# Staging of the scaled output rows in the expert down phase: new buffer for the first three output quarters, and the waits on both sides of it

A Trainium2 kernel in raw Bass, reviewed for correctness before it was run.

## The reference

~~~python
import numpy as np
import jax
import jax.numpy as jnp
def _softmax(x, axis=-1):
    return jax.nn.softmax(x, axis=axis)
def _gelu(x):
    return jax.nn.gelu(x, approximate=True)
def _silu(x):
    return jax.nn.silu(x)
def _sigmoid(x):
    return jax.nn.sigmoid(x)
def _layernorm(x, axis=-1, eps=1e-05):
    m = jnp.mean(x, axis=axis, keepdims=True)
    v = jnp.var(x, axis=axis, keepdims=True)
    return (x - m) / jnp.sqrt(v + eps)
def _scatter_add(tgt, idx, src, axis=0):
    return tgt.at[idx].add(src)
def _segment_sum(src, seg, n):
    return jax.ops.segment_sum(src, seg, n)
kernel_name = 'mk_xattn_ffn_d1_seqx_r2_4556ac'
def setup_inputs(seed: int=0):
    np.random.seed(seed)
    _w = jnp.asarray
    def _rec_inputs():
        import jax
        import jax.numpy as jnp
        _rk = jax.random.key(seed)
        x = -7.109e-05 + 0.9999 * jax.random.normal(jax.random.fold_in(_rk, 1), (4, 1024, 1024), jnp.float32)
        _lenS = 1024 - jax.random.randint(jax.random.fold_in(_rk, 7), (4,), 0, max(1, 1024 // 4) + 1, jnp.int32)
        _lenS2 = 1024 - jax.random.randint(jax.random.fold_in(_rk, 8), (4,), 0, max(1, 1024 // 4) + 1, jnp.int32)
        _ctx_512P = jax.random.normal(jax.random.fold_in(_rk, 11), (4, 16, 256), jnp.float32)
        _ctx_512c = jax.random.dirichlet(jax.random.fold_in(_rk, 511), 0.3 * jnp.ones((16,), jnp.float32), (4, 1024))
        _ctx_512t = jnp.einsum('bsk,bkd->bsd', _ctx_512c, _ctx_512P)
        _ctx_512t = _ctx_512t * jax.lax.rsqrt(jnp.mean(jnp.square(_ctx_512t)) + 1e-12) * 0.953939
        ctx_512 = 2.81802e-05 + 1.00001 * (_ctx_512t + 0.3 * jax.random.normal(jax.random.fold_in(_rk, 611), (4, 1024, 256), jnp.float32))
        return (x, ctx_512)
    x, ctx_512 = _rec_inputs()
    def _L0_xattn_setup():
        import jax, jax.numpy as jnp
        import numpy as np
        EPS = 1e-06
        IMAGE_DIMS = 1024
        key = jax.random.key(seed)
        k1, k2, k3 = jax.random.split(key, 3)
        B, I, J, D = (16, 1024, 1024, 256)
        p = jax.random.normal(k1, (B, I, J), dtype=jnp.float32)
        k_v = jax.random.normal(k2, (B, J, D), dtype=jnp.float32)
        W_k = jax.random.normal(k3, (D, D), dtype=jnp.float32) * (1.0 / np.sqrt(D))
        b_k = jnp.zeros((D,), dtype=jnp.float32)
        ln_gamma = jnp.ones((J,), dtype=jnp.float32)
        ln_beta = jnp.zeros((J,), dtype=jnp.float32)
        return {'p': p, 'k_v': k_v, 'W_k': W_k, 'b_k': b_k, 'ln_gamma': ln_gamma, 'ln_beta': ln_beta}
    _L0_xattn_all = _L0_xattn_setup()
    _L0_xattn_in = {k: v for k, v in _L0_xattn_all.items() if k in ('W_k', 'b_k', 'ln_gamma', 'ln_beta')}
    del _L0_xattn_all
    def _L0_ffn_setup():
        import jax, jax.numpy as jnp
        import numpy as np
        E = 8
        TOP_K = 2
        D = 1024
        M = 3584
        B, S = (2, 1024)
        key = jax.random.key(seed)
        kx, kg, k1, k2, k3 = jax.random.split(key, 5)
        x = jax.random.normal(kx, (B, S, D), dtype=jnp.float32)
        gate_w = jax.random.normal(kg, (D, E), dtype=jnp.float32) / np.sqrt(D)
        w1 = jax.random.normal(k1, (E, D, M), dtype=jnp.float32) / np.sqrt(D)
        w2 = jax.random.normal(k2, (E, M, D), dtype=jnp.float32) / np.sqrt(M)
        w3 = jax.random.normal(k3, (E, D, M), dtype=jnp.float32) / np.sqrt(D)
        return {'x': x, 'gate_w': gate_w, 'w1': w1, 'w2': w2, 'w3': w3}
    _L0_ffn_all = _L0_ffn_setup()
    _L0_ffn_in = {k: v for k, v in _L0_ffn_all.items() if k in ('gate_w', 'w1', 'w2', 'w3')}
    del _L0_ffn_all
    return {'x': x, 'ctx_512': ctx_512, 'L0_xattn_W_k': _L0_xattn_in['W_k'], 'L0_xattn_b_k': _L0_xattn_in['b_k'], 'L0_xattn_ln_gamma': _L0_xattn_in['ln_gamma'], 'L0_xattn_ln_beta': _L0_xattn_in['ln_beta'], 'L0_ffn_gate_w': _L0_ffn_in['gate_w'], 'L0_ffn_w1': _L0_ffn_in['w1'], 'L0_ffn_w2': _L0_ffn_in['w2'], 'L0_ffn_w3': _L0_ffn_in['w3']}
def reference(x, ctx_512, L0_xattn_W_k, L0_xattn_b_k, L0_xattn_ln_gamma, L0_xattn_ln_beta, L0_ffn_gate_w, L0_ffn_w1, L0_ffn_w2, L0_ffn_w3):
    import jax
    import jax.numpy as jnp
    def _L0_xattn_ref(p, k_v, W_k, b_k, ln_gamma, ln_beta):
        import jax, jax.numpy as jnp
        import numpy as np
        EPS = 1e-06
        IMAGE_DIMS = 1024
        kv = k_v @ W_k.T + b_k
        out = jnp.einsum('bij,bjd->bid', p, kv)
        scale = IMAGE_DIMS ** (-0.5)
        sim = jnp.einsum('bid,bjd->bij', out, kv) * scale
        mu = jnp.mean(sim, axis=-1, keepdims=True)
        var = jnp.var(sim, axis=-1, keepdims=True)
        sim = (sim - mu) * jax.lax.rsqrt(var + EPS) * ln_gamma + ln_beta
        attn = jax.nn.softmax(sim, axis=-1)
        return attn
    def _L0_ffn_ref(x, gate_w, w1, w2, w3):
        import jax, jax.numpy as jnp
        import numpy as np
        E = 8
        TOP_K = 2
        D = 1024
        M = 3584
        B, S = (2, 1024)
        b, s, d = x.shape
        x_flat = x.reshape(-1, d)
        router_logits = x_flat @ gate_w
        router_probs = jax.nn.softmax(router_logits, axis=-1)
        topk_w, topk_idx = jax.lax.top_k(router_probs, TOP_K)
        topk_w = topk_w / jnp.sum(topk_w, axis=-1, keepdims=True)
        idx_flat = topk_idx.reshape(-1)
        sort_idx = jnp.argsort(idx_flat)
        x_rep_sort = jnp.take(x_flat, sort_idx // TOP_K, axis=0)
        group_sizes = jnp.bincount(idx_flat, length=E).astype(jnp.int32)
        h = jax.lax.ragged_dot(x_rep_sort, w1, group_sizes)
        h = jax.nn.silu(h) * jax.lax.ragged_dot(x_rep_sort, w3, group_sizes)
        out_sort = jax.lax.ragged_dot(h, w2, group_sizes)
        inv_sort_idx = jnp.argsort(sort_idx)
        out_rep = jnp.take(out_sort, inv_sort_idx, axis=0).reshape(-1, TOP_K, d)
        out = jnp.einsum('tkd,tk->td', out_rep, topk_w)
        return out.reshape(b, s, d)
    x = x + _L0_xattn_ref(_layernorm(x, axis=-1), ctx_512, L0_xattn_W_k, L0_xattn_b_k, L0_xattn_ln_gamma, L0_xattn_ln_beta)
    x = x + _L0_ffn_ref(_layernorm(x, axis=-1), L0_ffn_gate_w, L0_ffn_w1, L0_ffn_w2, L0_ffn_w3)
    return x
_drawn_inputs = setup_inputs
def setup_inputs(seed=0):
    import zlib
    import numpy as np
    out = dict(_drawn_inputs(seed))
    spreads = {'L0_xattn_b_k': (0.0, 2.0),
     'L0_xattn_ln_gamma': (1.0, 0.6),
     'L0_xattn_ln_beta': (0.0, 2.0)}
    factors = {'ctx_512': 4.745, 'L0_xattn_W_k': 8.0}
    for name, (base, spread) in spreads.items():
        noise = np.random.default_rng([zlib.crc32(name.encode()), seed]).standard_normal(out[name].shape)
        drawn = base * np.exp(spread * noise) if base else spread * noise
        out[name] = jnp.asarray(drawn.astype(out[name].dtype))
    for name, factor in factors.items():
        out[name] = (out[name] * factor).astype(out[name].dtype)
    return out
~~~

## The kernel before

This version passed the check below.

Parts that the change does not touch are left out, as marked.

~~~python
import concourse.bass as bass
from concourse import mybir
from contextlib import ExitStack
F32 = mybir.dt.float32
F32R = mybir.dt.float32r
I32 = mybir.dt.int32
ALU = mybir.AluOpType
ACT = mybir.ActivationFunctionType
AX = mybir.AxisListType
P = 128
BATCH, SEQ, D = 4, 1024, 1024
CD = 256
E, M = 8, 3584
T = BATCH * SEQ
KT = D // P
MT = M // P
BANK = 512
UNIT = 4
UNITS = SEQ // (UNIT * P)
BT = SEQ // P
LIST = T
NOROW = T
PADROW = E * LIST
TAB = PADROW + 2 * BT * P
HALF = 512
KH = KT // 2
EP = 7
PAIRS = MT // 2
UNITS2 = 2 * PAIRS
PRODUCTS = UNITS2 * EP
STEPS = EP * PAIRS
GROUPS = 1 + (PAIRS - 2) // 3
SHORT = 2
LATE = STEPS - 8
DEEP = 3
FORMS = 7
EVENTS = 2 * EP + 1
TICKS = 2 * PAIRS + 11
OUTS = {1: 0, 4: 1, 5: 2, 6: 3}
HALVES_OUT = ((0, 0), (1, 0), (1, 1), (0, 1))
TURNS = {0: 1, 2: 2, 3: 3}
BLOCK_IN = {0: 0, 1: 1, 3: 2, 4: 3}
TAIL_IN = 3
AFTER_SUM = {5: (0,), 6: (1,), 7: (2,), 8: (3,)}
AFTER_TAIL = 6
FRESH_AT = {9: 0, 10: 1, 11: 2, 12: 3}
AFTER_HI = {2: (0,), 3: (1,), 4: (2,), 8: (3,), 9: (4,), 10: (5,), 11: (6,)}
H_FORM = (0, 2, 4, 1, 5, 6, 3)
W_FORM = ((False, 0, 0), (False, 1, 0), (True, 0, 0), (True, 0, 1), (False, 1, 1), (True, 1, 1), (True, 1, 0))
SLOTS = 2 * T // (2 * HALF) + E - 1
META = 16
META_STEPS = 44
WIDTHS = (512, 528, 544)
COLS = WIDTHS[-1]
TAIL = COLS - 4 * P
N8_MOST = COLS // 8
RING = 3
# ... lines 58 to 68 left out
W_ENTRIES, H_ENTRIES = (1, 2, 6), (4, 5, 7)
FRESH_FREE = (0, 4, 0, 4, 8, 8, 8)
SUM_OF = {1: 0, 4: 1, 2: 2, 5: 3}
X_PARTS = ((0, 0, 0), (3, 1, 0), (5, 3, 0), (4, 0, 1), (1, 2, 2), (2, 3, 3), (6, 1, 4))
assert SLOTS < META
LN_EPS, SIM_EPS = 1e-5, 1e-6
SIM_SCALE = 1024 ** -0.5
# ... lines 76 to 89 left out
def attend_and_route(nc, x, ctx_in, W_k, b_k, gamma, beta, gate_w, x1_out, x2_rows, table, meta, first_weights):
    with ExitStack() as st:
        def sb(name, shape, dt=F32):
            return st.enter_context(nc.sbuf_tensor(name, shape, dt))
        def sem(name):
            return st.enter_context(nc.semaphore(name))
# ... lines 96 to 161 left out
        ring = st.enter_context(nc.psum_tensor("ring", [P, RING, BANK], F32))
        simp = st.enter_context(nc.psum_tensor("simp", [P, 2, D], F32))
        rout = st.enter_context(nc.psum_tensor("rout", [P, BANK], F32))
# ... lines 165 to 481 left out
        def _(dve):
            V = nc.vector
# ... lines 484 to 659 left out
UNIT_STEPS = [("sim", 0, 2), ("scores", 0, 0), ("exp", 0, 0), ("choices", 0, 0), ("ranks", 0, 0), ("scores", 0, 1),
# ... lines 661 to 691 left out
ROUTING = ("choices", "ranks", "places")
CONTEXT = ("ctxT", "kvT", "kv")
HEAD_ROUTED = [(what, 0 if what in ROUTING else later * UNIT + r)
               for what, later, r in UNIT_STEPS[:UNIT_STEPS.index(("places", 0, 0)) + 1] if what not in CONTEXT]
HEAD = [step for step in HEAD_ROUTED if step[0] not in ROUTING]
PROLOGUE = [("ctxT", 0), ("kvT", 0), ("xstats", 0), ("norm", 0), ("norm", 1), ("turn1", 0), ("turn1", 1), ("kv", 0),
            ("norm", 2), ("norm", 3), ("turn1", 2), ("turn1", 3), ("outA", 0), ("outB", 0), ("sim", 0), ("stats", 0),
            ("sim", 1), ("stats", 1)] + HEAD
BODY = {last: body_order(last) for last in (False, True)}
AFTER = {last: ring_after(BODY[last])[1] for last in (False, True)}
RING_PRE, AFTER_PRE = ring_after([("turn2", -1)] + PROLOGUE)
RING_B = ring_after(BODY[False])[0]
POOL_PRE = sum(what in ("xstats", "stats", "x1") for what, t in PROLOGUE)
POOL_STEPS = UNITS + 2 * BT
DV_PRE = sum(what in ("scores", "x1") for what, t in PROLOGUE)
DV_STEPS = 2 * BT + 1 + 3 + 5 + 1 + 5 + 2 + 2 + 1 + 4 + 1
def experts(nc, w1, w3, w2, out, x2_rows, table, meta, raw13, s_raw13):
    with ExitStack() as st:
        def sb(name, shape, dt=F32):
            return st.enter_context(nc.sbuf_tensor(name, shape, dt))
        def sem(name):
            return st.enter_context(nc.semaphore(name))
        hd = nc.dram_tensor("hd", [PAIRS, FORMS, P, COLS], F32, kind="Internal").ap()
        w2s = nc.dram_tensor("w2s", [PAIRS, 2, P, D], F32, kind="Internal").ap()
        xh = sb("xh", [P, EP, KH, COLS], F32R)
        xl = sb("xl", [P, EP, KH, COLS], F32R)
        wh = sb("wh", [P, EP * KH * P], F32R)
        wl = sb("wl", [P, EP * KH * P], F32R)
        sums = sb("sums", [P, 4, KH, P])
        sil = sb("sil", [P, 4, COLS])
        hid = sb("hid", [P, 4, COLS])
        part = sb("part", [P, 3 * COLS])
        xg_0 = sb("xg_0", [P, D])
        w2v = sb("w2v", [P, 2 * COLS])
        tiny = sb("tiny", [P, KT, 2 * TAIL])
        id_g = sb("id_g", [P, 10, 2], I32)
        id_t = sb("id_t", [2 * TAIL, 2], I32)
        id_s = sb("id_s", [P, 2, 10], I32)
        id_f = sb("id_f", [P, 10])
        nowhere = sb("nowhere", [P, 2], I32)
        wt_s = sb("wt_s", [P, 10])
        ident = sb("ident2", [P, P])
        ticks = sb("ticks", [P, 3])
        free_at_start = sb("free_at_start", [P, 16])
        flat13 = [r.rearrange("p k m -> p (k m)") for r in raw13]
        s1, u2, v = (part[:, i * COLS:(i + 1) * COLS] for i in range(3))
        xg = [xg_0[:, :], flat13[0][:, D:2 * D]]
        xg_t = part[0:2 * TAIL, 0:D]
        raw2 = [flat13[0][:, 0:HALF], flat13[0][:, HALF:2 * HALF], part[:, 2 * COLS:2 * COLS + HALF],
                xg_0[:, 0:HALF], xg_0[:, HALF:2 * HALF]]
        rawh = [flat13[1][:, i * COLS:(i + 1) * COLS] for i in range(DEEP)]
        rawh += [w2v[:, 0:COLS], w2v[:, COLS:2 * COLS], part[:, 0:COLS]]
        whole = [hid[:, d, :] for d in range(4)]
        other = [w2v[:, 0:COLS], w2v[:, COLS:2 * COLS], part[:, 0:COLS], part[:, COLS:2 * COLS]]
        stage = [w2v[:, 0:D], xg_0[:, :]]
        a11, a21, a12, a22 = (t[:, dh * HALF:(dh + 1) * HALF] for t in stage for dh in range(2))
        flat_sil = sil[:, :, :].rearrange("p a n -> p (a n)")
        flat_hid = hid[:, :, :].rearrange("p a n -> p (a n)")
        first_x = [[xg_0[:, :], part[:, 0:D]], [flat_sil[:, 0:D], flat_sil[:, D:2 * D]]]
        steady = [sums[:, q, :, :] for q in range(4)]
        first_q = [steady, [flat_hid[:, q * HALF:(q + 1) * HALF].rearrange("p (k c) -> p k c", k=KH)
                            for q in range(4)]]
        yT = sil
        yT_of = [sil[:, d, :] for d in range(4)]
        ys = [[t[:, j * HALF:(j + 1) * HALF] for j in range(4)] + [tiny[:, :, :].rearrange("p k c -> p (k c)")]
              for t in (flat_sil, flat_sil, flat_sil, flat_hid)]
        pair = [st.enter_context(nc.psum_tensor(f"pair{i}", [P, 2, BANK], F32)) for i in range(4)]
        b1, b4, b2, b5 = pair
        s_raw2 = [sem(f"s_raw2_{i}") for i in range(len(raw2))]
        s_rawh = [sem(f"s_rawh_{i}") for i in range(len(rawh))]
        s_w2ld = sem("s_w2ld")
        s_w2sum = sem("s_w2sum")
        s_w2st = sem("s_w2st")
        s_t = sem("s_t")
        s_sst = sem("s_sst")
        s_acc = [sem(f"s_acc{d}") for d in range(4)]
        s_yv = sem("s_yv")
        s_xv = sem("s_xv")
        s_sum = sem("s_sum")
        s_whi = sem("s_whi")
        s_wlo = sem("s_wlo")
        s_prod = sem("s_prod")
        s_s1 = sem("s_s1")
        s_u2 = sem("s_u2")
        s_v = sem("s_v")
        s_c11 = sem("s_c11")
        s_c22 = sem("s_c22")
        s_c12 = sem("s_c12")
        s_c21 = sem("s_c21")
        s_sil = sem("s_sil")
        s_hid = sem("s_hid")
        s_hst = sem("s_hst")
        s_w2hi = sem("s_w2hi")
        s_w2lo = sem("s_w2lo")
        s_hhi = sem("s_hhi")
        s_hlo = sem("s_hlo")
        s_down = sem("s_down")
        s_yt = sem("s_yt")
        s_sc = sem("s_sc")
        s_added = sem("s_added")
        s_ids = sem("s_ids")
        s_wt = sem("s_wt")
        s_idp = sem("s_idp")
        s_idz = sem("s_idz")
        s_xg = sem("s_xg")
        s_xgt = sem("s_xgt")
        s_xfirst = [sem(f"s_xfirst{i}") for i in range(5)]
        s_xt = sem("s_xt")
        s_tt = sem("s_tt")
        s_quad = sem("s_quad")
        s_tq = sem("s_tq")
        s_xhi = sem("s_xhi")
        s_xlo = sem("s_xlo")
        s_thi = sem("s_thi")
        s_tlo = sem("s_tlo")
        s_xsum = sem("s_xsum")
        s_tsum = sem("s_tsum")
        s_ident = sem("s_ident")
        s_clear = sem("s_clear")
        s_tick = sem("s_tick")
# ... lines 812 to 817 left out
        def weight_part(a, e):
            if e in SUM_OF:
                return sums[:, SUM_OF[e], :, :]
            mt, kh = {0: (0, 0), 3: (0, 1), 6: (1, 1)}[e]
            return raw13[a][:, kh * KH:(kh + 1) * KH, mt * P:(mt + 1) * P]
# ... lines 823 to 905 left out
        def _(act):
            def copy(out, in_):
                return nc.scalar.activation(out, in_, ACT.Copy)
            def silu(out, in_):
                return nc.scalar.activation(out, in_, ACT.Silu)
            def weight_hi(s, i, a, e, fresh=False, first=False):
                if first:
                    pass
                elif fresh:
                    act.wait_ge(s_down, s * (STEPS * 4) + FRESH_FREE[e])
                else:
# ... lines 917 to 924 left out
            def unit(s, i, a, cols, after):
                g = s * UNITS2 + i * 2 + a
                product_done(s, i, a, 0)
                act.wait_ge(s_v, g + 1)
                copy(in_sbuf(s1, cols), in_psum(b1, cols)).then_inc(s_s1, 1)
                for e in range(EP):
                    if e == 3 and a == 0:
                        product_done(s, i, a, 3)
                        act.wait_ge(s_c11, g + 1)
                        silu(in_sbuf(sil[:, 0], cols), in_psum(b1, cols)).then_inc(s_c11, 1)
                    if e == 5 and a == 0:
                        act.wait_ge(s_c22, g + 1)
                        silu(sil[:, 3, 0:cols], sil[:, 3, 0:cols]).then_inc(s_sil, 1)
                    if e == 6 and a == 0:
                        act.wait_ge(s_c12, g + 2)
                        silu(sil[:, 1, 0:cols], sil[:, 1, 0:cols]).then_inc(s_sil, 1)
                    after(e)
                if a == 0:
                    act.wait_ge(s_c21, g + 2)
                    silu(sil[:, 2, 0:cols], sil[:, 2, 0:cols]).then_inc(s_sil, 1)
            def down_free(s, t, entries):
                last = pair_before(t)
                if last is None:
                    act.wait_ge(s_prod, s * PRODUCTS + (UNITS2 - 1) * EP + entries + EP)
                else:
                    act.wait_ge(s_down, s * (STEPS * 4) + 4 * last + 4 + 8)
            def w2_hi(s, t):
                b, par = w2_buffer(t), pair_buffer(t)
                nth, per_slot = uses(w2_buffer, t)
                down_free(s, t, W_ENTRIES[par])
                act.wait_ge(s_raw2[b], s * (per_slot * 16) + nth * 16 + 16)
                copy(down_w(wh, par), raw2[b]).then_inc(s_w2hi, 1)
            def h_hi(s, t, cols):
                b, par = h_buffer(t), pair_buffer(t)
                nth, per_slot = uses(h_buffer, t)
                down_free(s, t, H_ENTRIES[par])
                act.wait_ge(s_rawh[b], s * (per_slot * 16) + nth * 16 + 16)
                copy(down_h(wh, par)[:, 0:cols], rawh[b][:, 0:cols]).then_inc(s_hhi, 1)
            def pass_done(s, p, d):
                act.wait_ge(s_down, s * (STEPS * 4) + 4 * (p * PAIRS + PAIRS - 1) + d + 1 + 8)
            def results_out(s, p, cols):
                if p == 0:
                    for d in (0, 2):
                        pass_done(s, p, d)
                        act.wait_ge(s_hst, s * (PAIRS * 16) + PAIRS * 16 + 16)
                        copy(in_sbuf(whole[d], cols), in_psum(pair[d], cols)).then_inc(s_acc[d], 1)
                elif p == 5:
                    for d in range(4):
                        act.wait_ge(s_yv, s * 4 + d + 1)
                        copy(in_sbuf(other[d], cols), in_psum(pair[d], cols)).then_inc(s_acc[d], 1)
            def scaled_rows(s, p):
                k = OUTS[p]
                nh = HALVES_OUT[k][1]
                act.wait_ge(s_wt, s + 1)
                for j in (1, 3):
                    act.wait_ge(s_yt, s * 20 + 5 * k + (j + 2 if k == 3 else 5) + 5)
                    nc.scalar.activation(ys[k][j], pair[j][:, 0, :], ACT.Copy, scale=wt_s[:, j * 2 + nh:j * 2 + nh + 1]
                                         ).then_inc(s_acc[j], 1)
            def rows_quads(n, to, side, free=None):
                for q in range(4):
                    act.wait_ge(s_xt, n * 4 + q + 1)
                    if q == 0 and free is not None:
                        act.wait_ge(*free)
                    copy(to[q], by_k(pair[q][:, side, :])).then_inc(s_quad, 1)
            def next_quads(s, c, p):
                for q in range(4):
                    act.wait_ge(s_xt, s * 16 + 16 + c * 4 + q + 1)
                    if q == 0:
                        if c == 0:
                            act.wait_ge(s_wlo, s * PRODUCTS + PRODUCTS)
                        else:
                            act.wait_ge(s_xlo, s * (4 * EP) + (4 + c) * EP)
                    copy(steady[q], by_k(pair[q][:, 1, :])).then_inc(s_acc[q], 1)
            def rows_hi(n, c, i, quads, turned=None):
                e, q, ready = X_PARTS[i]
                if ready:
                    act.wait_ge(s_xsum, n * 4 + ready)
                elif turned is None:
                    act.wait_ge(s_quad, n * 4 + q + 1)
                else:
                    act.wait_ge(s_acc[q], turned)
                copy(xh[:, e, :, c * P:(c + 1) * P], quads[q]).then_inc(s_xhi, 1)
            def tail_quads(s):
                act.wait_ge(s_tt, s + 1)
                act.wait_ge(s_tlo, s * EP)
                act.wait_ge(s_sc, (s - 1) * 320 + 80)
                copy(tiny[:, :, :], pair[1][:, 1, :].rearrange("p (k c) -> p k c", k=KT)).then_inc(s_tq, 1)
            def tail_hi(s, i):
                e, q, ready = X_PARTS[i]
                if ready:
                    act.wait_ge(s_tsum, s * 4 + ready)
                else:
                    act.wait_ge(s_tq, s + 1)
                copy(xh[:, e, :, 4 * P:4 * P + TAIL], tail(q)).then_inc(s_thi, 1)
            def down_phase(s, cols):
                base = s * EVENTS + 1
                def step(t):
                    w2_hi(s, t)
                    h_hi(s, t, cols)
                next_quads(s, 0, -1)
                for p in range(EP):
                    block = BLOCK_IN.get(p)
                    turned = base + 2 * (p - 1) + 3
                    for n in range(2, PAIRS):
                        step(p * PAIRS + n)
                        if block is not None:
                            for i in AFTER_HI.get(n, ()):
                                rows_hi(s * 4 + 4 + block, block, i, steady, turned)
                        if p == TAIL_IN:
                            for i in AFTER_HI.get(n, ()):
                                tail_hi(s + 1, i)
                    if p < EP - 1:
                        step((p + 1) * PAIRS)
                        results_out(s, p, cols)
                        step((p + 1) * PAIRS + 1)
                    else:
                        weight_hi(s + 1, 0, 0, 0, fresh=True)
                        for e in range(1, 4):
                            weight_hi(s + 1, 0, 0, e, fresh=True)
                    if p in TURNS:
                        next_quads(s, TURNS[p], p)
                        if p + 1 == TAIL_IN:
                            tail_quads(s + 1)
                    else:
                        scaled_rows(s, p)
                for e in range(4, EP):
                    weight_hi(s + 1, 0, 0, e, fresh=True)
            def slot(s, cols):
                with act.Fori(0, PAIRS - 1) as i:
                    silu(free_at_start[:, 15:16], free_at_start[:, 14:15])
                    unit(s, i, 0, cols, lambda e: weight_hi(s, i, 1, e))
                    unit(s, i, 1, cols, lambda e: weight_hi(s, i + 1, 0, e))
                i = PAIRS - 1
                silu(free_at_start[:, 15:16], free_at_start[:, 14:15])
                unit(s, i, 0, cols, lambda e: weight_hi(s, i, 1, e))
                def begin_down(e):
                    if e < 2:
                        w2_hi(s, e)
                    elif e in (3, 4):
                        h_hi(s, e - 3, cols)
                unit(s, i, 1, cols, begin_down)
                down_phase(s, cols)
            act.wait_ge(s_clear, 1)
            for e in range(EP):
                weight_hi(0, 0, 0, e, first=True)
            for c in range(4):
                rows_quads(c, first_q[c % 2], 1 - c % 2,
                           free=((s_wlo, EP) if c == 0 else (s_xlo, (c - 1) * EP) if c > 1 else None))
                for i in range(EP):
                    rows_hi(c, c, i, first_q[c % 2])
            act.wait_ge(s_tt, 1)
            copy(tiny[:, :, :], pair[1][:, 1, :].rearrange("p (k c) -> p k c", k=KT)).then_inc(s_tq, 1)
            for i in range(EP):
                tail_hi(0, i)
            with act.Fori(0, SLOTS) as s:
                width = slot_value(act, 2, s, N8_MOST)
                with act.If(width > 0):
                    with act.If(width > BANK // 8):
                        with act.If(width > WIDTHS[-2] // 8):
                            slot(s, WIDTHS[-1])
                        with act.Else():
                            slot(s, WIDTHS[-2])
                        act.nop()
                    with act.Else():
                        slot(s, BANK)
                    act.nop()
        @block.vector
        def _(dve):
            V = nc.vector
            def less(out, a, b):
                return V.tensor_tensor(out, a, b, ALU.subtract)
            def plus(out, a, b):
                return V.tensor_tensor(out, a, b, ALU.add)
            def weight_sum(s, i, a, n, fresh=False):
                A11, A12, A21, A22 = (raw13[a][:, kh * KH:(kh + 1) * KH, mt * P:(mt + 1) * P]
                                      for mt in range(2) for kh in range(2))
                done = s * (PAIRS * 8) + i * 8 + a * 4
                if not fresh:
                    dve.wait_ge(s_wlo, s * PRODUCTS + i * (2 * EP) + a * EP - EP + (1, 4, 2, 5)[n] + 1)
                if n == 0:
                    dve.wait_ge(s_raw13[a], s * (PAIRS * 16) + i * 16 + 16)
                    less(sums[:, 0, :, :], A11, A21).then_inc(s_sum, 1)
                elif n == 1:
                    plus(sums[:, 1, :, :], A21, A22).then_inc(s_sum, 1)
                elif n == 2:
                    dve.wait_ge(s_sum, done + 2)
                    less(sums[:, 2, :, :], sums[:, 1, :, :], A11).then_inc(s_sum, 1)
                else:
                    dve.wait_ge(s_sum, done + 3)
                    less(sums[:, 3, :, :], A12, sums[:, 2, :, :]).then_inc(s_sum, 1)
            def row_sum(n, quads, i, turned=None):
                x11, x21, x12, x22 = quads
                if i == 0:
                    if turned is None:
                        dve.wait_ge(s_quad, n * 4 + 4)
                    else:
                        for q in range(4):
                            dve.wait_ge(s_acc[q], turned)
                    dve.wait_ge(s_xlo, n * EP + 1)
                    less(x11, x12, x11).then_inc(s_xsum, 1)
                elif i == 1:
                    less(x12, x22, x12).then_inc(s_xsum, 1)
                elif i == 2:
                    dve.wait_ge(s_xsum, n * 4 + 1)
                    dve.wait_ge(s_xlo, n * EP + 3)
                    less(x22, x22, x11).then_inc(s_xsum, 1)
                else:
                    dve.wait_ge(s_xsum, n * 4 + 3)
                    less(x21, x21, x22).then_inc(s_xsum, 1)
            def tail_sums(s):
                x11, x21, x12, x22 = (tail(q) for q in range(4))
                dve.wait_ge(s_tq, s + 1)
                dve.wait_ge(s_tlo, s * EP + 3)
                less(x11, x12, x11).then_inc(s_tsum, 1)
                less(x12, x22, x12).then_inc(s_tsum, 1)
                dve.wait_ge(s_tsum, s * 4 + 1)
                less(x22, x22, x11).then_inc(s_tsum, 1)
                dve.wait_ge(s_tsum, s * 4 + 3)
                less(x21, x21, x22).then_inc(s_tsum, 1)
            def weight_lo(s, i, a, e):
                dve.wait_ge(s_whi, s * PRODUCTS + i * (2 * EP) + a * EP + e + 1)
                less(by_k(entry(wl, e)), weight_part(a, e), by_k(entry(wh, e)).bitcast(F32)).then_inc(s_wlo, 1)
            def product_done(s, i, a, e):
                dve.wait_ge(s_prod, s * PRODUCTS + i * (2 * EP) + a * EP + e + 1 + EP)
            def down_sum(s, i, n):
                done = s * (PAIRS * 4) + i * 4
                if n == 0:
                    dve.wait_ge(s_w2ld, s * (PAIRS * 32) + i * 32 + 32)
                    plus(a22, a21, a22).then_inc(s_w2sum, 1)
                elif n == 1:
                    dve.wait_ge(s_w2sum, done + 1)
                    less(a21, a11, a21).then_inc(s_w2sum, 1)
                elif n == 2:
                    dve.wait_ge(s_w2sum, done + 2)
                    less(a11, a22, a11).then_inc(s_w2sum, 1)
                else:
# ... lines 1161 to 1208 left out
                    gate(1, 2)
                    dve.wait_ge(s_hid, pr * 3 + 2)
                    less(sil[:, 3, 0:cols], hid[:, 1, 0:cols], hid[:, 0, 0:cols]).then_inc(s_t, 1)
                    dve.wait_ge(s_t, pr * 4 + 1)
                    less(hid[:, 1, 0:cols], hid[:, 3, 0:cols], hid[:, 1, 0:cols]).then_inc(s_t, 1)
                    less(sil[:, 1, 0:cols], hid[:, 3, 0:cols], sil[:, 3, 0:cols]).then_inc(s_t, 1)
                product_done(s, i, a, 6)
                dve.wait_ge(s_u2, g + 1)
                plus(in_sbuf(to[:, 2], cols), in_sbuf(u2, cols), in_psum(b4, cols)).then_inc(s_c21, 1)
                after(6)
                if a == 0:
                    down_sum(s, i, 3)
                else:
                    dve.wait_ge(s_c21, g + 2)
                    gate(2, 3)
                    dve.wait_ge(s_hid, pr * 3 + 3)
                    dve.wait_ge(s_t, pr * 4 + 3)
                    less(sil[:, 2, 0:cols], hid[:, 2, 0:cols], sil[:, 1, 0:cols]).then_inc(s_t, 1)
            def w2_lo(s, t):
                b, par = w2_buffer(t), pair_buffer(t)
                dve.wait_ge(s_w2hi, s * STEPS + t + 1)
                less(down_w(wl, par), raw2[b], down_w(wh, par).bitcast(F32)).then_inc(s_w2lo, 1)
            def h_lo(s, t, cols):
                b, par = h_buffer(t), pair_buffer(t)
                dve.wait_ge(s_hhi, s * STEPS + t + 1)
                less(down_h(wl, par)[:, 0:cols], rawh[b][:, 0:cols], down_h(wh, par)[:, 0:cols].bitcast(F32)
                     ).then_inc(s_hlo, 1)
            def pass_done(s, p, d):
                dve.wait_ge(s_down, s * (STEPS * 4) + 4 * (p * PAIRS + PAIRS - 1) + d + 1 + 8)
            def results_out(s, p, cols):
                base = s * EVENTS + 1
                if p == 0:
                    for d in (1, 3):
                        pass_done(s, p, d)
                        dve.wait_ge(s_hst, s * (PAIRS * 16) + PAIRS * 16 + 16)
                        V.tensor_copy(in_sbuf(whole[d], cols), in_psum(pair[d], cols)).then_inc(s_acc[d], 1)
                    return
                for d in range(4):
                    pass_done(s, p, d)
                    if p == 1:
                        dve.wait_ge(s_acc[d], base + 2)
                        dve.wait_ge(s_sst, s * (PAIRS * 16) + PAIRS * 16 + 16)
                        to, add = yT_of[d], whole[d]
                    elif p == 2:
                        dve.wait_ge(s_acc[d], base + 2)
                        to, add = whole[d], whole[d]
                    elif p == 3:
                        dve.wait_ge(s_acc[d], base + 2 * 2 + 2)
                        if d == 0:
                            dve.wait_ge(s_w2st, s * (PAIRS * 32) + PAIRS * 32)
                            dve.wait_ge(s_tt, s + 2)
                        to, add = other[d], whole[d]
                    elif p in (4, 5):
                        dve.wait_ge(s_acc[d], base + 2 * 3 + 2)
                        dve.wait_ge(s_sc, s * 320 + 80 * OUTS[p])
                        to, add = yT_of[d], other[d]
                    else:
                        dve.wait_ge(s_xv, s * 4 + d + 1)
                        dve.wait_ge(s_sc, s * 320 + 80 * OUTS[p])
                        to, add = yT_of[d], whole[d]
                    plus(in_sbuf(to, cols), in_sbuf(add, cols), in_psum(pair[d], cols)
                         ).then_inc(s_yv if p == 5 else s_acc[d], 1)
            def merge(s, cols):
                for d in range(4):
                    dve.wait_ge(s_acc[d], s * EVENTS + 1 + 2 * 5 + 2)
                    plus(whole[d][:, 0:cols], whole[d][:, 0:cols], other[d][:, 0:cols]).then_inc(s_xv, 1)
            def scaled_rows(s, p, cols):
                k = OUTS[p]
                nh = HALVES_OUT[k][1]
                dve.wait_ge(s_wt, s + 1)
                if cols > BANK:
                    dve.wait_ge(s_tlo, s * EP + (EP if k == 0 else 2 * EP))
                    dve.wait_ge(s_yt, s * 20 + 5 * k + 1 + 5)
                    V.tensor_scalar(ys[k][4][0:TAIL, :], pair[0][0:TAIL, 1, :], wt_s[0:TAIL, 8 + nh:9 + nh], None,
                                    ALU.mult)
                for j in (0, 2):
                    dve.wait_ge(s_yt, s * 20 + 5 * k + (j + 2 if k == 3 else 5) + 5)
                    V.tensor_scalar(ys[k][j], pair[j][:, 0, :], wt_s[:, j * 2 + nh:j * 2 + nh + 1], None, ALU.mult
                                    ).then_inc(s_acc[j], 1)
            def rows_lo(n, c, i, quads):
                e, q, _ = X_PARTS[i]
                dve.wait_ge(s_xhi, n * EP + i + 1)
                cs = slice(c * P, (c + 1) * P)
                less(xl[:, e, :, cs], quads[q], xh[:, e, :, cs].bitcast(F32)).then_inc(s_xlo, 1)
            def tail_lo(s, i):
                e, q, _ = X_PARTS[i]
                dve.wait_ge(s_thi, s * EP + i + 1)
                cs = slice(4 * P, 4 * P + TAIL)
                less(xl[:, e, :, cs], tail(q), xh[:, e, :, cs].bitcast(F32)).then_inc(s_tlo, 1)
            def down_phase(s, cols):
                base = s * EVENTS + 1
                def step(t):
                    w2_lo(s, t)
                    h_lo(s, t, cols)
                for p in range(EP):
                    block = BLOCK_IN.get(p)
                    for n in range(2, PAIRS):
                        step(p * PAIRS + n)
                        if p == EP - 1 and n == 2:
                            merge(s, cols)
                        if p == EP - 1 and n in FRESH_AT:
                            weight_sum(s + 1, 0, 0, FRESH_AT[n], fresh=True)
                        if block is not None:
                            for i in AFTER_HI.get(n, ()):
                                rows_lo(s * 4 + 4 + block, block, i, steady)
                            for i in AFTER_SUM.get(n, ()):
                                row_sum(s * 4 + 4 + block, steady, i, base + 2 * (p - 1) + 3)
                        if p == TAIL_IN:
                            for i in AFTER_HI.get(n, ()):
                                tail_lo(s + 1, i)
                            if n == AFTER_TAIL:
                                tail_sums(s + 1)
                    if p < EP - 1:
                        step((p + 1) * PAIRS)
                        results_out(s, p, cols)
                        step((p + 1) * PAIRS + 1)
                    else:
                        weight_lo(s + 1, 0, 0, 0)
                        results_out(s, p, cols)
                        for e in range(1, 4):
                            weight_lo(s + 1, 0, 0, e)
                    if p in OUTS:
                        scaled_rows(s, p, cols)
                for e in range(4, EP):
                    weight_lo(s + 1, 0, 0, e)
            def slot(s, cols):
                with dve.Fori(0, PAIRS - 1) as i:
                    unit(s, i, 0, cols, lambda e: weight_lo(s, i, 1, e), lambda n: weight_sum(s, i, 1, n))
                    unit(s, i, 1, cols, lambda e: weight_lo(s, i + 1, 0, e), lambda n: weight_sum(s, i + 1, 0, n))
                i = PAIRS - 1
                unit(s, i, 0, cols, lambda e: weight_lo(s, i, 1, e), lambda n: weight_sum(s, i, 1, n))
# ... lines 1340 to 1353 left out
            V.memset(free_at_start[:, 7:8], 0.0).then_inc(s_sst, 16)
            V.memset(flat_sil[:, 2 * D:], 0.0)
            V.memset(flat_hid[:, 2 * D:], 0.0)
            V.memset(free_at_start[:, 14:15], 0.0).then_inc(s_clear, 1)
            A11, A12, A21, A22 = (raw13[0][:, kh * KH:(kh + 1) * KH, mt * P:(mt + 1) * P]
                                  for mt in range(2) for kh in range(2))
            dve.wait_ge(s_raw13[0], 16)
            less(sums[:, 0, :, :], A11, A21).then_inc(s_sum, 1)
            plus(sums[:, 1, :, :], A21, A22).then_inc(s_sum, 1)
            dve.wait_ge(s_sum, 2)
            less(sums[:, 2, :, :], sums[:, 1, :, :], A11).then_inc(s_sum, 1)
            dve.wait_ge(s_sum, 3)
            less(sums[:, 3, :, :], A12, sums[:, 2, :, :]).then_inc(s_sum, 1)
            for e in range(EP):
                weight_lo(0, 0, 0, e)
# ... lines 1369 to 1393 left out
        def _(pe):
            def parts_of(n):
                return [(0, 0, n)] if n <= BANK else [(0, 0, n // 2), (1, n // 2, n)]
            def unit(s, u, n):
                g = s * UNITS2 + u
                base = s * PRODUCTS + u * EP
                def product(e, to, begin):
# ... lines 1401 to 1408 left out
                    mm.then_inc(s_prod, 1)
                pe.wait_ge(s_xlo, s * (4 * EP) + 4 * EP)
                pe.wait_ge(s_tlo, s * EP + EP)
                for d in range(4):
# ... lines 1413 to 1505 left out
            def turn_back(s, p, k, width):
                def turn(j, steps):
                    r = TAIL if j == 4 else P
                    for d in range(4):
                        o = pair[0][0:r, 1, d * P:(d + 1) * P] if j == 4 else pair[j][:, 0, d * P:(d + 1) * P]
                        mm = pe.transpose(o, yT[:, d, j * P:j * P + r], ident[:, :])
                    mm.then_inc(s_yt, steps)
                for d in range(4):
                    pe.wait_ge(s_acc[d], s * EVENTS + 3 + 2 * p)
# ... lines 1515 to 1554 left out
            for i in range(8):
# ... lines 1556 to 1561 left out
                elif i == 2:
                    mm.then_inc(s_yt, 5)
            for c in range(4):
                def ready(q, c=c):
# ... lines 1566 to 1575 left out
        def _(pool):
            G = nc.gpsimd
# ... lines 1578 to 1599 left out
            def scatter(s, k, width, ticked):
                dh, nh = HALVES_OUT[k]
                p = list(OUTS)[k]
                for j in range(4):
                    pool.wait_ge(s_acc[j], s * EVENTS + 1 + 2 * p + 3)
                tick(ticked)
                def add(j, rows):
                    n = TAIL if j == 4 else P
                    pool.indirect_dma_start(
                        out=out_halves, out_offset=bass.IndirectOffsetOnAxis(ap=rows[0:n], axis=0),
                        in_=ys[k][j][0:n, :], in_offset=None, compute_op=ALU.add, bounds_check=2 * T - 1,
                        oob_is_err=False).then_inc(s_sc, 16)
                def row(j):
                    return id_s[:, dh, 2 * j + nh:2 * j + nh + 1]
# ... lines 1614 to 1640 left out
            def slot(s, width):
# ... lines 1642 to 1672 left out
                for k in range(1, 4):
                    scatter(s, k, width, ticked + 9 + k)
                pool.wait_ge(s_sc, s * 320 + 320)
                G.tensor_tensor(ticks[:, 2:3], ticks[:, 2:3], ticks[:, 1:2], ALU.add).then_inc(s_added, 1)
            G.iota(id_g[:, :, :], [[0, 10], [0, 2]], base=2 * T, channel_multiplier=0).then_inc(s_idz, 1)
# ... lines 1678 to 1701 left out
def moe_kernel(nc, x, ctx_in, W_k, b_k, gamma, beta, gate_w, w1, w2, w3, out):
    x2_rows = nc.dram_tensor("x2_rows", [T + 1, D], F32, kind="Internal").ap()
    table = nc.dram_tensor("table", [TAB, 2], I32, kind="Internal").ap()
    with ExitStack() as st:
        meta = st.enter_context(nc.sbuf_tensor("meta", [1, 4, META], I32))
        raw13 = [st.enter_context(nc.sbuf_tensor(f"raw13_{a}", [P, KT, 2 * P], F32))[:, :, :] for a in range(2)]
        s_raw13 = [st.enter_context(nc.semaphore(f"s_raw13_{a}")) for a in range(2)]
# ... lines 1709 to 1711 left out
_INS = ['x', 'ctx_512', 'L0_xattn_W_k', 'L0_xattn_b_k', 'L0_xattn_ln_gamma', 'L0_xattn_ln_beta', 'L0_ffn_gate_w',
        'L0_ffn_w1', 'L0_ffn_w2', 'L0_ffn_w3']
def kernel(**inputs):
# ... lines 1715 to 1719 left out
    for name in _INS:
        a = _np.ascontiguousarray(inputs[name])
        arrays[f"in_{name}"] = a
        args.append(nc.dram_tensor(f"in_{name}", a.shape, mybir.dt.from_np(a.dtype), kind="ExternalInput").ap())
    args.append(nc.dram_tensor("out_x", (BATCH, SEQ, D), F32, kind="ExternalOutput").ap())
# ... lines 1725 to 1728 left out
~~~

## The change

The change stages the scaled, turned-back rows of output quarters 0 to 2 in `sums` instead of `sil`, so they no longer overwrite the transposes' source `yT`. Each row block can then be scaled as soon as its own transpose is done. The next result can enter `sil` once the previous quarter's transposes have finished, without waiting for its scatter. New waits on `s_xlo` and `s_sc` keep the staged rows apart from the row quads and weight sums that also live in `sums`.

~~~diff
--- before.py
+++ after.py
@@ -752,10 +752,11 @@
         first_q = [steady, [flat_hid[:, q * HALF:(q + 1) * HALF].rearrange("p (k c) -> p k c", k=KH)
                             for q in range(4)]]
         yT = sil
         yT_of = [sil[:, d, :] for d in range(4)]
+        flat_sums = sums[:, :, :, :].rearrange("p q k c -> p (q k c)")
         ys = [[t[:, j * HALF:(j + 1) * HALF] for j in range(4)] + [tiny[:, :, :].rearrange("p k c -> p (k c)")]
-              for t in (flat_sil, flat_sil, flat_sil, flat_hid)]
+              for t in (flat_sums, flat_sums, flat_sums, flat_hid)]
         pair = [st.enter_context(nc.psum_tensor(f"pair{i}", [P, 2, BANK], F32)) for i in range(4)]
         b1, b4, b2, b5 = pair
         s_raw2 = [sem(f"s_raw2_{i}") for i in range(len(raw2))]
         s_rawh = [sem(f"s_rawh_{i}") for i in range(len(rawh))]
@@ -975,10 +976,13 @@
             def scaled_rows(s, p):
                 k = OUTS[p]
                 nh = HALVES_OUT[k][1]
                 act.wait_ge(s_wt, s + 1)
+                if k < 3:
+                    act.wait_ge(s_xlo, s * (4 * EP) + (6 if k == 0 else 8) * EP)
+                    act.wait_ge(s_sc, s * 320 + 80 * k)
                 for j in (1, 3):
-                    act.wait_ge(s_yt, s * 20 + 5 * k + (j + 2 if k == 3 else 5) + 5)
+                    act.wait_ge(s_yt, s * 20 + 5 * k + j + 2 + 5)
                     nc.scalar.activation(ys[k][j], pair[j][:, 0, :], ACT.Copy, scale=wt_s[:, j * 2 + nh:j * 2 + nh + 1]
                                          ).then_inc(s_acc[j], 1)
             def rows_quads(n, to, side, free=None):
                 for q in range(4):
@@ -993,8 +997,10 @@
                         if c == 0:
                             act.wait_ge(s_wlo, s * PRODUCTS + PRODUCTS)
                         else:
                             act.wait_ge(s_xlo, s * (4 * EP) + (4 + c) * EP)
+                        if c == 2:
+                            act.wait_ge(s_sc, s * 320 + 80)
                     copy(steady[q], by_k(pair[q][:, 1, :])).then_inc(s_acc[q], 1)
             def rows_hi(n, c, i, quads, turned=None):
                 e, q, ready = X_PARTS[i]
                 if ready:
@@ -1102,8 +1108,10 @@
                 if not fresh:
                     dve.wait_ge(s_wlo, s * PRODUCTS + i * (2 * EP) + a * EP - EP + (1, 4, 2, 5)[n] + 1)
                 if n == 0:
                     dve.wait_ge(s_raw13[a], s * (PAIRS * 16) + i * 16 + 16)
+                    if fresh:
+                        dve.wait_ge(s_sc, s * 320 - 80)
                     less(sums[:, 0, :, :], A11, A21).then_inc(s_sum, 1)
                 elif n == 1:
                     plus(sums[:, 1, :, :], A21, A22).then_inc(s_sum, 1)
                 elif n == 2:
@@ -1259,13 +1267,13 @@
                             dve.wait_ge(s_tt, s + 2)
                         to, add = other[d], whole[d]
                     elif p in (4, 5):
                         dve.wait_ge(s_acc[d], base + 2 * 3 + 2)
-                        dve.wait_ge(s_sc, s * 320 + 80 * OUTS[p])
+                        dve.wait_ge(s_yt, s * 20 + 5 * OUTS[p] + 5)
                         to, add = yT_of[d], other[d]
                     else:
                         dve.wait_ge(s_xv, s * 4 + d + 1)
-                        dve.wait_ge(s_sc, s * 320 + 80 * OUTS[p])
+                        dve.wait_ge(s_yt, s * 20 + 5 * OUTS[p] + 5)
                         to, add = yT_of[d], whole[d]
                     plus(in_sbuf(to, cols), in_sbuf(add, cols), in_psum(pair[d], cols)
                          ).then_inc(s_yv if p == 5 else s_acc[d], 1)
             def merge(s, cols):
@@ -1280,10 +1288,13 @@
                     dve.wait_ge(s_tlo, s * EP + (EP if k == 0 else 2 * EP))
                     dve.wait_ge(s_yt, s * 20 + 5 * k + 1 + 5)
                     V.tensor_scalar(ys[k][4][0:TAIL, :], pair[0][0:TAIL, 1, :], wt_s[0:TAIL, 8 + nh:9 + nh], None,
                                     ALU.mult)
+                if k < 3:
+                    dve.wait_ge(s_xlo, s * (4 * EP) + (6 if k == 0 else 8) * EP)
+                    dve.wait_ge(s_sc, s * 320 + 80 * k)
                 for j in (0, 2):
-                    dve.wait_ge(s_yt, s * 20 + 5 * k + (j + 2 if k == 3 else 5) + 5)
+                    dve.wait_ge(s_yt, s * 20 + 5 * k + j + 2 + 5)
                     V.tensor_scalar(ys[k][j], pair[j][:, 0, :], wt_s[:, j * 2 + nh:j * 2 + nh + 1], None, ALU.mult
                                     ).then_inc(s_acc[j], 1)
             def rows_lo(n, c, i, quads):
                 e, q, _ = X_PARTS[i]
~~~

## The check

The check is the build for the chip, then a run in the instruction-level simulator with its race detector on. The run must end, and the outputs must be finite and agree with the reference within bounds. The ways it can end:

A. it passes
B. a data race: two accesses to the same memory (SBUF, PSUM or DRAM) that nothing orders, a PSUM bank conflict among them
C. a semaphore race: a wait that different increments can meet, or an increment or clear that is not ordered with a wait and can change what the wait sees
D. deadlock or hang: instructions wait on each other for ever, whether the build finds the cycle, the simulator stops, or the run times out
E. NaN or inf turns up in an output or on the way
F. wrong values: finite, but they differ from the reference by more than the check allows
G. a read of memory that was never written or still holds another tile's data, or an access out of bounds
H. the build refuses the kernel: no space, an operand or instruction that the hardware rules do not allow, or a check of the builder such as low-precision accumulation
I. the chip stops the program with an error

## The review, before the run

**`sums` as a staging buffer.** It holds 4·4·128 = 2048 columns, so `ys[k][j]` is exactly `steady[j]`. From pass 1 on, the uses in one slot run in this order:
- block 1 in pass 1, then quarter 0;
- block 2 in pass 3, then block 3 in pass 4;
- quarter 1 after pass 4 and quarter 2 after pass 5;
- fresh weight sums in pass 6.

**Free for quarters 0 and 1.** `s_xlo` starts with 4·7 from the prologue. Block b of slot s therefore ends at s·28 + (5+b)·7. Block 1 gives 6·EP and block 3 gives 8·EP, as written. `rows_lo` waits on `s_xhi`, so the ACT reads are covered too. Safe.

**Scatter of quarter 0 against block 2.** `next_quads` with c = 2 waits for `s_sc` at s·320+80. `tail_quads` already waited for the same value just after it, so a new hang is unlikely. Safe.

**Scatter of quarter 2 against fresh weight sums.** `weight_sum(s + 1, ..., fresh=True)` waits for (s+1)·320−80 = s·320+240, which is quarters 0 to 2. Only n = 0 waits, and the rest follow on the same engine. Scatter 2 needs only pass 5's `s_acc`, so there is no cycle.

**`sil` reuse.** `results_out` for passes 4, 5 and 6 waits for `s_yt` at s·20+5·OUTS[p]+5. With the initial 5, that is every transpose of the previous quarter. No scatter reads `sil` any more. Safe.

**`s_yt` per block.** The tail counts first (`5 * k + 1 + 5`), then block j at j+2. Quarter 3 already used these values. The PE loop is hidden, but a coarser increment would only delay the wait. Each j and the tail have separate PSUM banks.

**Semaphore ambiguity on `s_sc`.** Scatter k+1 needs `s_acc` from both ACT and DVE, and both waited for scatter k first. Increments of two quarters do not mix in these waits.

**`tiny`, the tail rows.** This is the doubtful place. `ys[k][4]` is `tiny` for all four quarters and did not move. DVE writes it when `cols > BANK`, and the scatter's `add(4, ...)` reads it by DMA. Before the change, `results_out` made DVE wait for `s_sc` at 80·OUTS[p] ahead of `scaled_rows`, which protected `tiny` as well as `sil`. That wait is gone. The new `dve.wait_ge(s_sc, s * 320 + 80 * k)` stands below `V.tensor_scalar(ys[k][4][0:TAIL, :], ...)`. Taking each quarter in turn:
- **k = 1:** scatter 0 must be over. ACT waited for 80 in `next_quads` c = 2 and in `tail_quads`. DVE followed through `s_acc` in `row_sum` and `s_tq` in `tail_sums`. Ordered.
- **k = 3:** the fresh weight sum on DVE waited for 240 in pass 6, before `scaled_rows`. Ordered.
- **k = 2:** scatter 1 must be over, at s·320+160. Before the tail write, DVE waits for `s_down`, `s_acc` at base+8, `s_yt` at s·20+15, `s_wt`, `s_tlo` and `s_yt` at s·20+16. These come from PE, ACT, DVE's own work or the early weight load. Pass 5 has no row block and no `next_quads`. ACT waits for 160 only in its own `scaled_rows(5)`, which DVE does not wait for. PE needs the scaling of quarter 1 finished, not its scatter. No visible wait puts scatter 1's DMA read of `tiny` before DVE's overwrite.

A whole pass lies between the two, so the values would probably be right. The accesses still lack a semaphore path, which a race detector reports.

**Does the wide path run?** About 8192/8 = 1024 rows go to each expert, with a spread of a few tens. An expert with 1025 to 1088 rows should take a 528 or 544 slot. At least one such expert is almost certain, so the tail code executes.

**Numerics and shapes.** The arithmetic is the same, and the dtypes and 512-column widths match.

The least trusted place is the DVE tail write in `scaled_rows` for k = 2. The remaining doubt is an ordering in the hidden Pool or PE lines.

A 0.17, B 0.72, C 0.02, D 0.04, E 0.005, F 0.03, G 0.005, H 0.005, I 0.005

Forecast: B

## The result

The version failed with a data race.

~~~text
RaceCondition: Single-core race (core 0)
WRITE(tiny) without proper synchronization with prior op READ(tiny) that updates s_sc to 800, but this WRITE only waited on s_sc >= 720. The prior op is SDMA packets on SWDGE queue 0 (qPoolDynamic) engines 0,1,2,3,4,5,6,7,8,9,10,11,12,13,14,15 (#351 on engine 0).
Prior Instruction I-15338 :  PL DMACopy out=[dt.float32@out_x_set:[[512, 8192], [1, 512]]] in=[dt.float32@tiny_set:[[512, 32], [1, 512]], dt.int32@id_s_set+18:[[20, 32], [1, 1]], R[Pool_val_8191_15336]] queue=qPoolDynamic mode=Copy oob_is_err=False cce_op=AluOpType.add single_packet=False ant_dge_precooked=False  update:S[s_sc]+=16
Current Instruction I-9973 : DVE TensorScalarPtr wait:S[s_yt]>=R[DVE_tmp_9970] out=[dt.float32@tiny_set:[[512, 32], [1, 512]]] in=[dt.float32@pair0_set+512:[[1024, 32], [1, 512]], dt.float32@wt_s_set+9:[[10, 32], [1, 1]]] op0=AluOpType.mult reverse0=False op1=AluOpType.bypass reverse1=False apply_transpose=False is_tensor_scalar_addr=False is_scalar_tensor_tensor=False is_tensor_tensor_scan=False negate_second_output=False 
~~~

## The repair

A later version passed the same check. Against the failing version:

~~~diff
--- before.py
+++ after.py
@@ -1280,18 +1280,19 @@
                 for d in range(4):
                     dve.wait_ge(s_acc[d], s * EVENTS + 1 + 2 * 5 + 2)
                     plus(whole[d][:, 0:cols], whole[d][:, 0:cols], other[d][:, 0:cols]).then_inc(s_xv, 1)
             def scaled_rows(s, p, cols):
                 k = OUTS[p]
                 nh = HALVES_OUT[k][1]
                 dve.wait_ge(s_wt, s + 1)
                 if cols > BANK:
                     dve.wait_ge(s_tlo, s * EP + (EP if k == 0 else 2 * EP))
+                    dve.wait_ge(s_sc, s * 320 + 80 * k)
                     dve.wait_ge(s_yt, s * 20 + 5 * k + 1 + 5)
                     V.tensor_scalar(ys[k][4][0:TAIL, :], pair[0][0:TAIL, 1, :], wt_s[0:TAIL, 8 + nh:9 + nh], None,
                                     ALU.mult)
                 if k < 3:
                     dve.wait_ge(s_xlo, s * (4 * EP) + (6 if k == 0 else 8) * EP)
                     dve.wait_ge(s_sc, s * 320 + 80 * k)
                 for j in (0, 2):
                     dve.wait_ge(s_yt, s * 20 + 5 * k + j + 2 + 5)
                     V.tensor_scalar(ys[k][j], pair[j][:, 0, :], wt_s[:, j * 2 + nh:j * 2 + nh + 1], None, ALU.mult
~~~

## Why

**The fault.** Scatter k reads its tail rows from `ys[k][4]`, and this is the one buffer `tiny` for all four quarters. The change moved only the first four blocks of quarters 0 to 2 into `flat_sums`. `tiny` is therefore still written again for every quarter, and each new write must come after the previous scatter has read it.

Before the change, `results_out` on DVE did this with `dve.wait_ge(s_sc, s * 320 + 80 * OUTS[p])`, which stands ahead of `scaled_rows` in passes 4, 5 and 6. That line protected `sil`, and it protected `tiny` as well. The change replaced it by `dve.wait_ge(s_yt, s * 20 + 5 * OUTS[p] + 5)`, which shows that the transposes have finished and says nothing about the scatter.

The new `dve.wait_ge(s_sc, s * 320 + 80 * k)` stands in the `k < 3` block, below the `V.tensor_scalar(ys[k][4][0:TAIL, :], ...)` that writes `tiny`. It comes too late for the tail.

**The message, counted out.**
- The reader uses `id_s_set+18`. `row(j)` takes `id_s[:, dh, 2 * j + nh...]`, and one `dh` holds 10 columns. So 18 = 10·1 + 2·4 + 0, which is j = 4, dh = 1, nh = 0. In `HALVES_OUT` that is k = 1.
- The writer uses `wt_s_set+9` = 8 + nh, so nh = 1, which is k = 2 or k = 3. Its input `pair0_set+512` is `pair[0][0:TAIL, 1, :]`, so it is the tail write in `scaled_rows`.
- The scatters of one slot add 4·80 = 320 to `s_sc`. Scatter 1 ends at s·320 + 160. With s = 2 this is 800, the value in the message.
- The last `s_sc` value that DVE itself waited for is s·320 + 80·1 = 720, in `scaled_rows` of pass 4 (k = 1). That is the 720 in the message. A writer with k = 3 would already have passed 880, in `weight_sum(..., fresh=True)`, so the writer is k = 2, in pass 5.

Between the two points DVE waits on `s_w2hi`, `s_hhi`, `s_down`, `s_acc`, `s_yt`, `s_wt` and `s_tlo`. The run shows that none of these carries the end of scatter 1.

**The other quarters.** For k = 1 the needed 80 arrives through ACT, which waits for it in `next_quads` (c = 2) and `tail_quads`. DVE follows by `s_acc` and `s_tq`. For k = 3, `weight_sum` with `fresh` has waited for s·320 + 240 on DVE itself. For k = 0 the `results_out` of its own pass, p = 1, had no `s_sc` wait in the passing version either, and the removed waits of the slot before reached no further than scatter 2, so the change took nothing away there. What orders it against scatter 3 is not shown in full in the printed lines.

**The repair.** It adds one line, `dve.wait_ge(s_sc, s * 320 + 80 * k)`, inside `if cols > BANK:` and above the tail write. For k = 2 in slot 2 it waits for 800. That is the full end of scatter 1, so it is a cure and does not merely silence the detector.

The wait cannot form a cycle through the scaling. Scatter 1 needs the `s_acc` increments of pass 4, and DVE and ACT make those earlier in their code. The repaired version ended and passed.

The old copy of the wait below is now redundant on wide slots. It is still needed when `cols` equals `BANK`. The new staging in `sums`, its `s_xlo` waits and the changed `s_yt` counts remain as they were and are not part of the fault.

**Not settled.** The evidence does not say why slot 2 is reported and not slot 0 or 1. The slot widths are not printed, and only wide slots run the tail.

## On a chip

It could do harm: the engines run in parallel and only semaphores order them, as the Trainium skill's "Trainium Architecture — The Big Picture" states, so a late scatter 1 would add tail rows already overwritten by quarter 2 to the output. A whole pass lies between the two accesses, so the usual timing may hide it. This rests on that page and the code; nothing was run on a chip.

## The review in hindsight

The review named the cause and chose the right letter. The deciding step was to ask which buffers the removed `s_sc` wait had protected besides `sil`, and to notice that `ys[k][4]` had not moved. It then set the new wait against the write in line order and took the quarters one by one until k = 2 had no path. The tool's 800 against 720 confirms both the quarter and the missing wait.

Two small flaws are real. Its list of DVE's waits before the k = 2 write leaves out `s_w2hi` and `s_hhi` of the steps in pass 5, though these do not carry scatter 1 either. It also says "Taking each quarter in turn" but lists only k = 1, 2 and 3. The k = 0 write against the previous slot's scatter 3 was not closed. The comparison with the passing version would have closed it: `results_out` for p = 1 had no `s_sc` wait before the change, and the removed waits reached no further than scatter 2, so nothing was lost there.

"At least one such expert is almost certain" was an estimate from row counts and not a count. The run bears out the conclusion that a wide slot occurs, since the tail code executed.

## What to carry to other kernels

When a change removes or weakens a wait, list every buffer that the old wait ordered, not only the one that was moved. A small side buffer shared by all rounds is easily left behind. Then check that the replacement wait stands above every write it must guard, the conditional ones included, and repeat the check for each round, because other waits may cover some rounds by accident.
